# A change to a kernel

A Trainium2 kernel in Tile for eight cores. Each change is traced through the code before it is run; then its result is given, and at the end why.

## The inputs

From the reference program:

~~~python
kernel_name = 'mk_seq_preln_d1_jaxref_r4_a92396'
~~~

The reference program's inputs, by name, type and shape, before any split over the cores:

~~~text
L0_attn_x: bfloat16 [4, 2048, 256]
L0_attn_Wq: bfloat16 [256, 256]
L0_attn_Wk: bfloat16 [256, 256]
L0_attn_Wv: bfloat16 [256, 256]
L0_attn_Wo: bfloat16 [256, 256]
L0_attn_bo: bfloat16 [256]
L0_ffn_w1: bfloat16 [8, 256, 128]
L0_ffn_b1: bfloat16 [8, 128]
L0_ffn_w2: bfloat16 [8, 128, 256]
L0_ffn_b2: bfloat16 [8, 256]
L0_ffn_centroids: bfloat16 [8, 256]
L0_ffn_w_route: bfloat16 [8, 256]
~~~

## The kernel

This version passes the check below.

~~~python
import numpy as np
import ml_dtypes
import concourse.bass as bass
from concourse import mybir
from concourse.libnrt import get_dma_mask_from_physical, logical_to_physical_core_id, PhysicalAddress
BF = mybir.dt.bfloat16
F32 = mybir.dt.float32
ALU = mybir.AluOpType
ACTF = mybir.ActivationFunctionType
AX = mybir.AxisListType
NT = 16
H = 16
CHUNKS = [(0, 512), (512, 768), (768, 1024)]
def input_shard_spec():
    return {"L0_attn_x": (("core_a", "core_b"), None, None)}
def _tables():
    bf = ml_dtypes.bfloat16
    ident = np.eye(128, dtype=np.float32)
    J = np.zeros((128, 128), np.float32)
    for s in range(4):
        for d in range(16):
            for a in range(2):
                J[32 * s + 16 * a + d, 32 * s + d] = 1.0
                J[32 * s + 16 * a + d, 32 * s + 16 + d] = 1.0
    const = np.concatenate([ident, J], axis=1).astype(bf)
    inv = 1.0 / 10000.0 ** (np.arange(0, 16, 2, dtype=np.float32) / 16)
    rope = np.zeros((2, 128, 2048), np.float32)
    mask = np.zeros((2, 128, 64), np.float32)
    for p in range(2):
        pos = np.zeros(2048)
        for j in range(NT):
            i = 64 * j + np.arange(64)
            pos[128 * j:128 * j + 64] = 2 * i + p
            pos[128 * j + 64:128 * j + 128] = 2 * i + 1 - p
        ang = pos[None, :].astype(np.float32) * np.repeat(inv, 2)[:, None]
        for s in range(4):
            rope[p, 32 * s:32 * s + 16] = np.cos(ang)
            rope[p, 32 * s + 16:32 * s + 32] = np.sin(ang)
        c = np.arange(64)[None, :]
        r = np.arange(64)[:, None]
        mask[p, :64] = r <= c
        mask[p, 64:] = (r <= c) if p == 1 else (r < c)
    sel = np.zeros((8, 8, 128), np.float32)
    for e in range(8):
        sel[e, e] = 1.0
    return const, rope.astype(bf), mask.astype(bf), sel.astype(bf)
def kernel(tc, ins, outs):
    nc = tc.nc
    const_np, rope_np, mask_np, sel_np = _tables()
    const_d = nc.inline_tensor(const_np, name="const_tab")
    rope_d = nc.inline_tensor(rope_np, name="rope_tab")
    mask_d = nc.inline_tensor(mask_np, name="mask_tab")
    sel_d = nc.inline_tensor(sel_np.reshape(8, 1024), name="sel_tab")
    x = ins["L0_attn_x"]
    out = outs[0]
    sb = tc.sbuf_pool(name="sb", bufs=1)
    wk_pool = tc.sbuf_pool(name="wk", bufs=3)
    p_pool = tc.sbuf_pool(name="pp", bufs=5)
    ps_s = tc.psum_pool(name="ps_s", bufs=3)
    ps_acc = tc.psum_pool(name="ps_acc", bufs=1)
    ps_m = tc.psum_pool(name="ps_m", bufs=1)
    with sb as sb, wk_pool as wk, p_pool as pp, ps_s as ps_s, ps_acc as ps_acc, ps_m as ps_m:
        _body(tc, nc, ins, out, x, const_d, rope_d, mask_d, sel_d, sb, wk, pp, ps_s, ps_acc, ps_m)
def _body(tc, nc, ins, out, x, const_d, rope_d, mask_d, sel_d, sb, wk, pp, ps_s, ps_acc, ps_m):
    V, A, G, T, S = nc.vector, nc.scalar, nc.gpsimd, nc.tensor, nc.sync
    const = sb.tile([128, 256], BF, name="const")
    ident = const[:, 0:128]
    Jm = const[:, 128:256]
    rope = sb.tile([128, 2048], BF, name="rope")
    mask = sb.tile([128, 64], BF, name="mask")
    sel = sb.tile([8, 1024], BF, name="sel")
    xt = sb.tile([128, NT, 256], BF, name="xt")
    xh = [sb.tile([128, 4, 256], BF, name=f"xh{i}") for i in range(2)]
    XT = sb.tile([128, 2, 2048], BF, name="XT")
    KT = [sb.tile([128, 2048], BF, name=f"KT{g}") for g in range(4)]
    QT = [sb.tile([128, 1024], BF, name=f"QT{g}") for g in range(4)]
    VP = sb.tile([128, NT, H, 32], BF, name="VP")
    xres = sb.tile([128, 8, 256], BF, name="xres")
    bo_b = sb.tile([128, 256], BF, name="bo_b")
    wq = sb.tile([128, 2, 256], BF, name="wq")
    wkk = sb.tile([128, 2, 256], BF, name="wkk")
    wv = sb.tile([128, 2, 256], BF, name="wv")
    wo = sb.tile([128, 2, 256], BF, name="wo")
    WqT = sb.tile([128, 2, 4, 4, 32], BF, name="WqT")
    WkT = sb.tile([128, 2, 4, 4, 32], BF, name="WkT")
    WvT = sb.tile([128, 2, 256], BF, name="WvT")
    WoT = sb.tile([128, 2, 256], BF, name="WoT")
    w1 = sb.tile([128, 2, 8, 128], BF, name="w1")
    w2 = sb.tile([128, 8, 256], BF, name="w2")
    b1r = sb.tile([8, 128], BF, name="b1r")
    b1 = sb.tile([128, 8], F32, name="b1")
    b2 = sb.tile([8, 256], BF, name="b2")
    rc = sb.tile([8, 2, 256], BF, name="rc")
    WRT = sb.tile([128, 2, 2, 8], BF, name="WRT")
    stat = sb.tile([128, NT, 6], F32, name="stat")
    mv = sb.tile([128, NT, 2], F32, name="mv")
    vp1 = sb.tile([128, NT], F32, name="vp1")
    rstd = sb.tile([128, NT], F32, name="rstd")
    expm = sb.tile([128, 16], F32, name="expm")
    mine = sb.tile([128, 8, 256], BF, name="mine")
    land = sb.tile([128, 8, 8, 256], BF, name="land")
    res1 = sb.tile([128, 8, 256], F32, name="res1")
    gT = sb.tile([8, 1024], BF, name="gT")
    hiT = sb.tile([128, 2, 1024], BF, name="hiT")
    OTS = {q0: [sb.tile([128, q1 - q0], BF, name=f"OT{q0}_{g}") for g in range(4)] for q0, q1 in CHUNKS}
    hs = sb.tile([128, 8, 1024], BF, name="hs")
    A.dma_start(out=const[:], in_=const_d[:, :])
    A.dma_start(out=wkk[:], in_=ins["L0_attn_Wk"].rearrange("(h o) i -> o h i", h=2))
    A.dma_start(out=wq[:], in_=ins["L0_attn_Wq"].rearrange("(h o) i -> o h i", h=2))
    p_sp = S.partition_id() % 2
    xv = x[0].rearrange("(j i two) d -> two i j d", two=2, i=64)
    xr = x[0].rearrange("(t i two) d -> two i t d", two=2, i=128)
    def load_x(m):
        js = slice(4 * m, 4 * m + 4)
        S.dma_start(out=xt[0:64, js, :], in_=xv[bass.ds(p_sp, 1), :, js, :])
        S.dma_start(out=xt[64:128, js, :], in_=xv[bass.ds(1 - p_sp, 1), :, js, :])
    load_x(0)
    S.dma_start(out=rope[:, 0:512], in_=rope_d[bass.ds(p_sp, 1), :, 0:512])
    load_x(1)
    S.dma_start(out=rope[:, 512:1024], in_=rope_d[bass.ds(p_sp, 1), :, 512:1024])
    S.dma_start(out=wv[:], in_=ins["L0_attn_Wv"].rearrange("(h o) i -> o h i", h=2))
    S.dma_start(out=mask[:], in_=mask_d[bass.ds(p_sp, 1), :, :])
    load_x(2)
    S.dma_start(out=rope[:, 1024:2048], in_=rope_d[bass.ds(p_sp, 1), :, 1024:2048])
    load_x(3)
    S.dma_start(out=xres[:], in_=xr[bass.ds(p_sp, 1), :, :, :])
    S.dma_start(out=wo[:], in_=ins["L0_attn_Wo"].rearrange("(h o) i -> o h i", h=2))
    for kf in range(2):
        S.dma_start(out=w1[:, kf], in_=ins["L0_ffn_w1"].rearrange("e (k i) h -> k i e h", k=2)[kf])
    S.dma_start(out=w2[:], in_=ins["L0_ffn_w2"].rearrange("e h d -> h e d"))
    S.dma_start(out=bo_b[:], in_=ins["L0_attn_bo"][None, :].broadcast_to([128, 256]))
    S.dma_start(out=sel[:], in_=sel_d[:, :])
    S.dma_start(out=b1r[:], in_=ins["L0_ffn_b1"][:, :])
    S.dma_start(out=b2[:], in_=ins["L0_ffn_b2"][:, :])
    S.dma_start(out=rc[:, 0, :], in_=ins["L0_ffn_w_route"][:, :])
    S.dma_start(out=rc[:, 1, :], in_=ins["L0_ffn_centroids"][:, :])
    ebase = sb.tile([128, 1], F32, name="ebase")
    G.memset(ebase[:], float(np.e))
    G.memset(expm[:, 0:8], -0.5)
    G.memset(expm[:, 8:16], 0.5)
    dumi = sb.tile([128, 1], F32, name="dumi")
    A.activation(dumi[:], expm[:, 0:1], ACTF.Exp)
    half = [ps_m.tile([128, 2, 256], F32, name="m")]
    turn = [0]
    def mtile(shape, dt=F32):
        ap = half[0][0:shape[0], turn[0], :]
        turn[0] ^= 1
        if dt == BF:
            ap = ap.bitcast(BF)
        n = int(np.prod(shape[1:]))
        ap = ap[:, 0:n]
        if len(shape) == 3:
            return ap.rearrange("p (a b) -> p a b", a=shape[1])
        if len(shape) == 4:
            return ap.rearrange("p (a b c) -> p a b c", a=shape[1], b=shape[2])
        return ap
    def stile(shape, dt=F32):
        return ps_s.tile(shape, dt, name="s", tag="s")
    def prep_qk(w, WT, big):
        pt = big([128, 2, 256], BF)
        for kf in range(2):
            for oh in range(2):
                T.transpose(pt[:, kf, 128 * oh:128 * oh + 128], w[:, oh, 128 * kf:128 * kf + 128], ident)
        src = pt[:].rearrange("p k (h d) -> p (k h) d", d=16)
        dst = WT[:].rearrange("p k g s c -> p (k g s) c")
        A.copy(dst[:, :, 0:16], src)
        A.mul(dst[:, :, 16:32:2], src[:, :, 1:16:2], -1.0)
        A.copy(dst[:, :, 17:32:2], src[:, :, 0:16:2])
    def prep_plain(w, WT, big):
        pt = big([128, 2, 256], BF)
        for kf in range(2):
            for oh in range(2):
                T.transpose(pt[:, kf, 128 * oh:128 * oh + 128], w[:, oh, 128 * kf:128 * kf + 128], ident)
        V.tensor_copy(WT[:], pt[:])
    def ln_stats(m):
        js = slice(4 * m, 4 * m + 4)
        for j in range(4 * m, 4 * m + 4):
            V.bn_stats(stat[:, j, :], xt[:, j, :])
            V.bn_aggr(mv[:, j, :], stat[:, j, :])
        V.tensor_scalar_add(vp1[:, js], mv[:, js, 1], 1e-5)
        G.tensor_tensor(rstd[:, js], vp1[:, js], expm[:, 0:4], ALU.pow)
    def ln_norm(m):
        for j in range(4 * m, 4 * m + 4):
            V.tensor_scalar(xh[m % 2][:, j % 4, :], xt[:, j, :], mv[:, j, 0:1], rstd[:, j:j + 1], ALU.subtract, ALU.mult)
    def ln_T(m, h, big, eng):
        pt = big([128, 2, 2, 128], BF)
        for jj in range(2):
            for kf in range(2):
                T.transpose(pt[:, kf, jj, :], xh[m % 2][:, 2 * h + jj, 128 * kf:128 * kf + 128], ident)
        c0 = 512 * m + 256 * h
        evac(eng, XT[:, :, c0:c0 + 256], pt[:].rearrange("p k j t -> p k (j t)"))
    def evac(eng, dst, src):
        if eng == "a":
            A.copy(dst, src)
        else:
            V.tensor_copy(dst, src)
    def k_proj(g, c0, w, big):
        cs = slice(c0, c0 + w)
        ps = big([128, w])
        for kf in range(2):
            T.matmul(ps[:], WkT[:, kf, g].rearrange("p s c -> p (s c)"), XT[:, kf, cs], start=kf == 0, stop=kf == 1)
        V.tensor_tensor(KT[g][:, cs], ps[:], rope[:, cs], ALU.mult)
    def q_proj(g, c0, w, big, eng):
        js = slice(c0 // 64, (c0 + w) // 64)
        ps = big([128, w])
        xo = XT[:].rearrange("p k (j t) -> p k j t", t=128)
        for kf in range(2):
            T.matmul(ps[:], WqT[:, kf, g].rearrange("p s c -> p (s c)"), xo[:, kf, js, 0:64], start=kf == 0, stop=kf == 1)
        km = wk.tile([128, w], BF, name="qm", tag=f"qm{w}", bufs=3 if w == 256 else 1)
        ro = rope[:].rearrange("p (j t) -> p j t", t=128)[:, js, 0:64]
        V.tensor_tensor(km[:].rearrange("p (j t) -> p j t", t=64), ps[:].rearrange("p (j t) -> p j t", t=64), ro, ALU.mult)
        yield
        ps2 = big([128, w])
        T.matmul(ps2[:], Jm, km[:], start=True, stop=True)
        evac(eng, QT[g][:, c0:c0 + w], ps2[:])
    def v_proj(j, big):
        ps = big([128, 256])
        for kf in range(2):
            T.matmul(ps[:], XT[:, kf, 128 * j:128 * j + 128], WvT[:, kf, :], start=kf == 0, stop=kf == 1)
        V.tensor_copy(VP[:, j, :, 0:16], ps[:].rearrange("p (h d) -> p h d", d=16))
    def run(gen):
        for _ in gen:
            pass
    def bank_units(q0, q1):
        pieces = []
        for j in range(q1 // 64):
            qs = max(q0, 64 * j)
            pieces.append((j, qs, q1 - qs))
        units, used = [], []
        for pc in pieces:
            for i, u in enumerate(units):
                if used[i] + pc[2] <= 512:
                    u.append((pc, used[i]))
                    used[i] += pc[2]
                    break
            else:
                units.append([(pc, 0)])
                used.append(pc[2])
        return list(zip(units, used))
    acc_cur = {}
    def emit_S(q):
        (q0, q1), g, unit, used = q["chunk"], q["g"], q["unit"], q["used"]
        for j, qs, w in [u[0] for u in unit]:
            ensure(f"K{g}_{j // 4}")
        for m in range(q0 // 256, q1 // 256):
            ensure(f"Q{g}_{m}")
        tiles = [stile([128, 2, 512]) for _ in range(2)]
        for (j, qs, w), off in unit:
            for s in range(4):
                T.matmul(tiles[s // 2][:, s % 2, off:off + w], KT[g][32 * s:32 * s + 32, 128 * j:128 * j + 128],
                         QT[g][32 * s:32 * s + 32, qs:qs + w], start=True, stop=True)
        P = pp.tile([128, 4, 512], BF, name="P")
        q["P"] = P
        for t in range(2):
            A.activation(P[:, 2 * t:2 * t + 2, 0:used], tiles[t][:, :, 0:used], ACTF.Exp, scale=1.0 / 16.0)
    def emit_mask(q):
        P = q["P"]
        for (j, qs, w), off in q["unit"]:
            if 64 * j >= q["chunk"][0]:
                G.tensor_tensor(P[:, :, off:off + 64], P[:, :, off:off + 64],
                                mask[:].unsqueeze(1).broadcast_to([128, 4, 64]), ALU.mult)
    def emit_PV(q):
        (q0, q1), g, unit = q["chunk"], q["g"], q["unit"]
        for j, qs, w in [u[0] for u in unit]:
            ensure(f"V{j // 4}")
        if q["first"]:
            acc_cur["t"] = ps_acc.tile([128, 512], F32, name="acc")
        acc = acc_cur["t"]
        n = len(unit)
        for i, ((j, qs, w), off) in enumerate(unit):
            for s in range(4):
                T.matmul(acc[32 * s:32 * s + 32, qs - q0:qs - q0 + w], VP[:, j, 4 * g + s, :],
                         q["P"][:, s, off:off + w], start=q["first"] and i == 0,
                         stop=q["last"] and i == n - 1)
        if q["last"]:
            V.tensor_copy(OTS[q0][g][:, 0:q1 - q0], acc[:, 0:q1 - q0])
            if g == 3:
                done.add(f"O{q0}")
    def tok_tail(t, o, big, OT):
        pt = big([128, 4, 128], BF)
        for g in range(4):
            T.transpose(pt[:, g, :], OT[g][:, o:o + 128], ident)
        pv = pt[:].rearrange("p g (s c) -> p (g s) c", c=32)
        rec = wk.tile([128, 16, 1], F32, name="rec")
        V.reciprocal(rec[:], pv[:, :, 16:17])
        an = wk.tile([128, 16, 16], BF, name="an")
        V.tensor_tensor(an[:], pv[:, :, 0:16], rec[:].broadcast_to([128, 16, 16]), ALU.mult)
        yield
        pt2 = big([128, 2, 128], BF)
        anf = an[:].rearrange("p h d -> p (h d)")
        for kf in range(2):
            T.transpose(pt2[:, kf, :], anf[:, 128 * kf:128 * kf + 128], ident)
        aT = wk.tile([128, 2, 128], BF, name="aT")
        V.tensor_copy(aT[:], pt2[:])
        yield
        po = big([128, 256])
        for kf in range(2):
            T.matmul(po[:], aT[:, kf, :], WoT[:, kf, :], start=kf == 0, stop=kf == 1)
        x1 = res1[:, t, :]
        V.tensor_tensor(x1, po[:], x1, ALU.add)
        st2 = wk.tile([128, 6], F32, name="st2")
        mv2 = wk.tile([128, 2], F32, name="mv2")
        V.bn_stats(st2[:], x1)
        V.bn_aggr(mv2[:], st2[:])
        pin = wk.tile([128, 2], F32, name="pin")
        V.tensor_scalar_add(pin[:, 0:1], mv2[:, 1:2], 1e-5)
        V.tensor_scalar_max(pin[:, 1:2], mv2[:, 1:2], 0.0)
        pw = wk.tile([128, 2], F32, name="pw")
        G.tensor_tensor(pw[:], pin[:], expm[:, 7:9], ALU.pow)
        yield 3
        xh32 = wk.tile([128, 256], F32, name="xh32")
        V.tensor_scalar(xh32[:], x1, mv2[:, 0:1], pw[:, 0:1], ALU.subtract, ALU.mult)
        hl = wk.tile([128, 2, 256], BF, name="hl")
        G.tensor_copy(hl[:, 0, :], xh32[:])
        G.tensor_tensor(hl[:, 1, :], xh32[:], hl[:, 0, :], ALU.subtract)
        ninv = wk.tile([128, 1], F32, name="ninv")
        V.tensor_scalar(ninv[:], pw[:, 0:1], pw[:, 1:2], 16.0, ALU.mult, ALU.mult)
        V.tensor_scalar_max(ninv[:], ninv[:], 1e-12)
        V.reciprocal(ninv[:], ninv[:])
        yield 3
        pt3 = big([128, 2, 2, 128], BF)
        for hl_i in range(2):
            for kf in range(2):
                T.transpose(pt3[:, hl_i, kf, :], hl[:, hl_i, 128 * kf:128 * kf + 128], ident)
        loT = wk.tile([128, 2, 128], BF, name="loT")
        V.tensor_copy(hiT[:, :, 128 * t:128 * t + 128], pt3[:, 0])
        V.tensor_copy(loT[:], pt3[:, 1])
        yield
        pr = big([128, 16])
        for i in range(4):
            lt = hiT[:, i % 2, 128 * t:128 * t + 128] if i < 2 else loT[:, i % 2, :]
            T.matmul(pr[:], lt, WRT[:, i % 2].rearrange("p a e -> p (a e)"), start=i == 0, stop=i == 3)
        prs = wk.tile([128, 16], F32, name="prs")
        V.tensor_copy(prs[:], pr[:])
        lg = wk.tile([128, 8], F32, name="lg")
        V.scalar_tensor_tensor(lg[:], prs[:, 8:16], ninv[:], prs[:, 0:8], ALU.mult, ALU.add)
        mx = wk.tile([128, 8], F32, name="mx")
        V.max(mx[:], lg[:])
        dl = wk.tile([128, 1], F32, name="dl")
        V.tensor_tensor(dl[:], mx[:, 1:2], mx[:, 0:1], ALU.subtract)
        ed = wk.tile([128, 1], F32, name="ed")
        G.tensor_tensor(ed[:], ebase[:], dl[:], ALU.pow)
        yield 3
        ge = wk.tile([128, 2, 8], F32, name="ge")
        om = wk.tile([128, 1], F32, name="om")
        V.tensor_scalar(om[:], ed[:], -1.0, 1.0, ALU.mult, ALU.add)
        V.tensor_scalar(ge[:, 0, :], lg[:], mx[:, 0:1], om[:], ALU.is_ge, ALU.mult)
        V.tensor_scalar(ge[:, 1, :], lg[:], mx[:, 1:2], ed[:], ALU.is_ge, ALU.mult)
        V.tensor_tensor(ge[:, 0, :], ge[:, 0, :], ge[:, 1, :], ALU.add)
        sm = wk.tile([128, 1], F32, name="sm")
        V.tensor_reduce(sm[:], ge[:, 0, :], AX.X, ALU.add)
        V.reciprocal(sm[:], sm[:])
        gb = wk.tile([128, 8], BF, name="gb")
        V.tensor_scalar(gb[:], ge[:, 0, :], sm[:], None, ALU.mult)
        pg = big([8, 128], BF)
        T.transpose(pg[:], gb[:], ident)
        V.tensor_copy(gT[:, 128 * t:128 * t + 128], pg[:])
        yield
    def ffn_up(c0, w, big):
        for e in range(8):
            ph = big([128, 1024])
            for b0 in range(0, w, 512):
                n = min(512, w - b0)
                for kf in range(2):
                    T.matmul(ph[:, b0:b0 + n], w1[:, kf, e, :], hiT[:, kf, c0 + b0:c0 + b0 + n], start=kf == 0, stop=kf == 1)
            A.activation(hs[:, e, c0:c0 + w], ph[:, 0:w], ACTF.Gelu, bias=b1[:, e:e + 1])
    def gate_mul(e, c0, w, big):
        cs = slice(c0, c0 + w)
        pgb = big([128, w])
        T.matmul(pgb[:], sel[:, 128 * e:128 * e + 128], gT[:, cs], start=True, stop=True)
        V.tensor_tensor(hs[:, e, cs], hs[:, e, cs], pgb[:], ALU.mult)
    def ffn_down(t, big):
        ts = slice(128 * t, 128 * t + 128)
        po = big([128, 256])
        for e in range(8):
            T.matmul(po[:], hs[:, e, ts], w2[:, e, :], start=e == 0, stop=False)
        T.matmul(po[:], gT[:, ts], b2[:, :], start=False, stop=True)
        V.tensor_tensor(mine[:, t, :], po[:], res1[:, t, :], ALU.add)
        yield
    done = set()
    tasks = []
    def add(name, gen, deps=()):
        tasks.append((name, gen, deps))
    clock = [0]
    hold = {}
    def step_task(tk):
        try:
            hold[tk[0]] = clock[0] + (next(tk[1]) or 1)
        except StopIteration:
            tasks.remove(tk)
            done.add(tk[0])
    def bg_step(n):
        for tk in list(tasks):
            if n and all(d in done for d in tk[2]) and hold.get(tk[0], 0) <= clock[0]:
                step_task(tk)
                n -= 1
    def ensure(name):
        while name not in done:
            tk = [t for t in tasks if t[0] == name]
            if not tk:
                raise RuntimeError(name)
            for d in tk[0][2]:
                ensure(d)
            step_task(tk[0])
    def seq(*fns):
        for f in fns:
            r = f()
            if r is not None:
                yield from r
            yield
    def ln_task(m):
        for j in range(4 * m, 4 * m + 4):
            V.bn_stats(stat[:, j, :], xt[:, j, :])
            V.bn_aggr(mv[:, j, :], stat[:, j, :])
            if j % 2:
                yield
        js = slice(4 * m, 4 * m + 4)
        V.tensor_scalar_add(vp1[:, js], mv[:, js, 1], 1e-5)
        G.tensor_tensor(rstd[:, js], vp1[:, js], expm[:, 0:4], ALU.pow)
        yield 3
        ln_norm(m)
        yield
        ln_T(m, 0, mtile, "v")
        yield
        ln_T(m, 1, mtile, "v")
        yield
    def k_task(g, m):
        for h in range(2):
            k_proj(g, 512 * m + 256 * h, 256, mtile)
            yield
    def q_task(g, m):
        yield from q_proj(g, 256 * m, 256, mtile, "v")
        yield
    def v_task(m):
        for j in range(4 * m, 4 * m + 4):
            v_proj(j, mtile)
            yield
    def vset_task():
        for m in range(1, 4):
            G.memset(VP[:, 4 * m:4 * m + 4, :, 16:32], 0.0)
            G.memset(VP[:, 4 * m:4 * m + 4, :, 16:17], 1.0)
            yield
        for r in range(8):
            G.memset(land[:, r].bitcast(F32), 0.0)
            yield 2
    def prep_task():
        for t in range(8):
            G.tensor_tensor(res1[:, t, :], xres[:, t, :], bo_b[:], ALU.add)
            yield
        prep_plain(wo, WoT, mtile)
        yield
        pb = mtile([128, 8], BF)
        T.transpose(pb[:], b1r[:], ident[0:8, 0:8])
        V.tensor_copy(b1[:], pb[:])
        yield
        sq = wk.tile([8, 256], F32, name="sq", bufs=1)
        V.tensor_tensor(sq[:], rc[:, 1, :], rc[:, 1, :], ALU.mult)
        ss = wk.tile([8, 1], F32, name="ss")
        V.tensor_reduce(ss[:], sq[:], AX.X, ALU.add)
        G.tensor_tensor(ss[:], ss[:], expm[0:8, 8:9], ALU.pow)
        yield 3
        V.tensor_scalar_max(ss[:], ss[:], 1e-12)
        V.reciprocal(ss[:], ss[:])
        V.tensor_scalar(rc[:, 1, :], rc[:, 1, :], ss[:], None, ALU.mult)
        yield
        pw_ = mtile([128, 2, 2, 8], BF)
        for kf in range(2):
            for a in range(2):
                T.transpose(pw_[:, kf, a, :], rc[:, a, 128 * kf:128 * kf + 128], ident[0:8, 0:8])
        V.tensor_copy(WRT[:], pw_[:])
        yield
    def tail_task(q0, t, big):
        yield from tok_tail(t, 128 * t - q0, big, OTS[q0])
    def gate_task(e, c0, w):
        for b0 in range(c0, c0 + w, 256):
            gate_mul(e, b0, 256, mtile)
            yield
    def down_task(t):
        yield from ffn_down(t, mtile)
        yield
    quads = []
    for ch in CHUNKS:
        us = bank_units(*ch)
        for g in range(4):
            for i, (u, used) in enumerate(us):
                quads.append(dict(chunk=ch, g=g, unit=u, used=used, first=i == 0, last=i == len(us) - 1))
    with tc.manual_schedule():
        for m in range(2):
            ln_stats(m)
        G.memset(VP[:, 0:4, :, 16:32], 0.0)
        G.memset(VP[:, 0:4, :, 16:17], 1.0)
        prep_qk(wkk, WkT, stile)
        prep_qk(wq, WqT, stile)
        for m in range(2):
            ln_norm(m)
            for h in range(2):
                ln_T(m, h, stile, "a")
        done.update(["L0", "L1", "K0_0", "K0_1", "Q0_0", "Q0_1"])
        k_proj(0, 0, 512, stile)
        qg = q_proj(0, 0, 512, stile, "a")
        next(qg)
        prep_plain(wv, WvT, stile)
        k_proj(0, 512, 512, stile)
        run(qg)
        add("VS", vset_task())
        add("V0", v_task(0))
        for g in range(1, 4):
            for m in range(2):
                add(f"Q{g}_{m}", q_task(g, m))
                add(f"K{g}_{m}", k_task(g, m))
                if g == 1 and m == 0:
                    add("V1", v_task(1))
        add("L2", ln_task(2))
        add("prep", prep_task())
        for m in (2, 3):
            if m == 3:
                add("L3", ln_task(3), ["L2"])
            add(f"V{m}", v_task(m), [f"L{m}"])
            for g in range(4):
                add(f"K{g}_{m}", k_task(g, m), [f"L{m}"])
                add(f"Q{g}_{m}", q_task(g, m), [f"L{m}"])
        for q0, q1 in CHUNKS[:-1]:
            for t in range(q0 // 128, q1 // 128):
                add(f"T{t}", tail_task(q0, t, mtile), [f"O{q0}", "prep"] + ([f"T{t - 2}"] if t >= 2 else []))
        for e in range(8):
            add(f"G{e}", gate_task(e, 0, 768), ["UP"])
        for t in range(6):
            add(f"D{t}", down_task(t), [f"G{e}" for e in range(8)])
        n = len(quads)
        for i, q in enumerate(quads):
            clock[0] += 1
            if "UP" not in done and all(f"T{t}" in done for t in range(6)):
                ffn_up(0, 768, stile)
                done.add("UP")
            emit_S(q)
            if i >= 2:
                emit_mask(quads[i - 2])
            bg_step(2)
            if i >= 3:
                emit_PV(quads[i - 3])
            bg_step(1)
        for i in (n - 2, n - 1):
            emit_mask(quads[i])
        for i in (n - 3, n - 2, n - 1):
            emit_PV(quads[i])
        for t in (6, 7):
            add(f"T{t}", tail_task(768, t, stile), ["O768", "prep"])
        ensure("T6")
        ensure("T7")
        if "UP" not in done:
            for t in range(6):
                ensure(f"T{t}")
            ffn_up(0, 768, stile)
            done.add("UP")
        ffn_up(768, 256, stile)
        while tasks:
            clock[0] += 1
            bg_step(2)
        for e in range(8):
            gate_mul(e, 768, 256, stile)
        for t in (6, 7):
            run(ffn_down(t, stile))
    with tc.collective(replica_groups=[list(range(8))], shared_outs=[land[:]], sems=1) as cc:
        for arm in tc.SwitchCoreId([mybir.EngineType.Pool]):
            r = arm.logical % 8
            base = arm.logical - r
            phys0 = logical_to_physical_core_id(base, arm.node_id_4)
            dst = PhysicalAddress.from_phys(phys0, node_id=arm.node_id_4)
            cc.remote_dma(land[:, r], mine[:], remote_sem=cc.sems[0], pid=dst.pnc, routing_id=dst.rid,
                          dma_engine_mask=get_dma_mask_from_physical(int(arm) % 128, phys0))
            if r == 0:
                n = 0
                for k in range(8):
                    ph = logical_to_physical_core_id(base + k, arm.node_id_4)
                    n += bin(get_dma_mask_from_physical(ph, phys0)).count("1")
                cc.wait_inc(cc.sems[0], n, acquire=[land[:]])
    for r in range(8):
        ov = out[r // 2].rearrange("(t i two) d -> two i t d", i=128, two=2)[r % 2]
        eng = S if r % 2 else A
        eng.dma_start(out=ov, in_=land[:, r])
~~~

## The check

Each version is built for the chip and then run in the instruction-level simulator with its race detector on. The run must end, and the outputs must be finite and agree with the reference within bounds. A version can fail by a data race, a semaphore race, a deadlock, NaN or inf, wrong values, a read of memory that it has not written, or a refusal by the build. The simulator fills memory that was never written with NaN and refuses most reads of bytes that still belong to an earlier tile. Tile gives a tile its slot at its first write; tiles of one tag take their slots in the order in which the code first writes them, while other ready work may be reordered; a deadlock over slots is found when the kernel is built.

## Change 1, to the kernel above

~~~diff
--- before.py
+++ after.py
@@ -55,8 +55,8 @@
     out = outs[0]
     sb = tc.sbuf_pool(name="sb", bufs=1)
     wk_pool = tc.sbuf_pool(name="wk", bufs=3)
-    p_pool = tc.sbuf_pool(name="pp", bufs=5)
-    ps_s = tc.psum_pool(name="ps_s", bufs=3)
+    p_pool = tc.sbuf_pool(name="pp", bufs=8)
+    ps_s = tc.psum_pool(name="ps_s", bufs=1)
     ps_acc = tc.psum_pool(name="ps_acc", bufs=1)
     ps_m = tc.psum_pool(name="ps_m", bufs=1)
     with sb as sb, wk_pool as wk, p_pool as pp, ps_s as ps_s, ps_acc as ps_acc, ps_m as ps_m:
@@ -154,8 +154,27 @@
         if len(shape) == 4:
             return ap.rearrange("p (a b c) -> p a b c", a=shape[1], b=shape[2])
         return ap
+    SP = ps_s.tile([128, 6, 512], F32, name="s")
+    lane = [0, 0]
+    def view(ap, shape, dt):
+        if dt == BF:
+            ap = ap.bitcast(BF)
+        ap = ap[0:shape[0], 0:int(np.prod(shape[1:]))]
+        if len(shape) == 3:
+            return ap.rearrange("p (a b) -> p a b", a=shape[1])
+        if len(shape) == 4:
+            return ap.rearrange("p (a b c) -> p a b c", a=shape[1], b=shape[2])
+        return ap
     def stile(shape, dt=F32):
-        return ps_s.tile(shape, dt, name="s", tag="s")
+        k = lane[0]
+        lane[0] = (k + 1) % 3
+        return view(SP[:, 2 * k:2 * k + 2, :].rearrange("p a b -> p (a b)"), shape, dt)
+    def unit_tile():
+        k = lane[1]
+        lane[1] = (k + 1) % 3
+        if k == 2:
+            return SP[:, 4:6, :].rearrange("p a (b c) -> p (a b) c", b=2), (0, 2, 1, 3)
+        return SP[:, 0:4, 256 * k:256 * k + 256], (0, 1, 2, 3)
     def prep_qk(w, WT, big):
         pt = big([128, 2, 256], BF)
         for kf in range(2):
@@ -225,11 +244,14 @@
         pieces = []
         for j in range(q1 // 64):
             qs = max(q0, 64 * j)
-            pieces.append((j, qs, q1 - qs))
+            while qs < q1:
+                w = min(256, q1 - qs) if (q1 - qs) % 256 == 0 or q1 - qs < 256 else (q1 - qs) % 256
+                pieces.append((j, qs, w))
+                qs += w
         units, used = [], []
         for pc in pieces:
             for i, u in enumerate(units):
-                if used[i] + pc[2] <= 512:
+                if used[i] + pc[2] <= 256:
                     u.append((pc, used[i]))
                     used[i] += pc[2]
                     break
@@ -238,25 +260,25 @@
                 used.append(pc[2])
         return list(zip(units, used))
     acc_cur = {}
-    def emit_S(q):
+    def emit_S(q, warm):
         (q0, q1), g, unit, used = q["chunk"], q["g"], q["unit"], q["used"]
         for j, qs, w in [u[0] for u in unit]:
             ensure(f"K{g}_{j // 4}")
-        for m in range(q0 // 256, q1 // 256):
-            ensure(f"Q{g}_{m}")
-        tiles = [stile([128, 2, 512]) for _ in range(2)]
+            for m in range(qs // 256, (qs + w - 1) // 256 + 1):
+                ensure(f"Q{g}_{m}")
+        q["P"] = pp.tile([128, 4, 256], BF, name="P")
+        st, order = unit_tile()
+        for _ in range(warm):
+            T.matmul(st[:, 0, :], ident, XT[:, 0, 0:256], start=True, stop=True)
         for (j, qs, w), off in unit:
-            for s in range(4):
-                T.matmul(tiles[s // 2][:, s % 2, off:off + w], KT[g][32 * s:32 * s + 32, 128 * j:128 * j + 128],
+            for s in order:
+                T.matmul(st[:, s, off:off + w], KT[g][32 * s:32 * s + 32, 128 * j:128 * j + 128],
                          QT[g][32 * s:32 * s + 32, qs:qs + w], start=True, stop=True)
-        P = pp.tile([128, 4, 512], BF, name="P")
-        q["P"] = P
-        for t in range(2):
-            A.activation(P[:, 2 * t:2 * t + 2, 0:used], tiles[t][:, :, 0:used], ACTF.Exp, scale=1.0 / 16.0)
+        A.activation(q["P"][:, :, 0:used], st[:, :, 0:used], ACTF.Exp, scale=1.0 / 16.0)
     def emit_mask(q):
         P = q["P"]
         for (j, qs, w), off in q["unit"]:
-            if 64 * j >= q["chunk"][0]:
+            if 64 * j == qs:
                 G.tensor_tensor(P[:, :, off:off + 64], P[:, :, off:off + 64],
                                 mask[:].unsqueeze(1).broadcast_to([128, 4, 64]), ALU.mult)
     def emit_PV(q):
@@ -307,7 +329,7 @@
         V.tensor_scalar_max(pin[:, 1:2], mv2[:, 1:2], 0.0)
         pw = wk.tile([128, 2], F32, name="pw")
         G.tensor_tensor(pw[:], pin[:], expm[:, 7:9], ALU.pow)
-        yield 3
+        yield 5
         xh32 = wk.tile([128, 256], F32, name="xh32")
         V.tensor_scalar(xh32[:], x1, mv2[:, 0:1], pw[:, 0:1], ALU.subtract, ALU.mult)
         hl = wk.tile([128, 2, 256], BF, name="hl")
@@ -317,7 +339,7 @@
         V.tensor_scalar(ninv[:], pw[:, 0:1], pw[:, 1:2], 16.0, ALU.mult, ALU.mult)
         V.tensor_scalar_max(ninv[:], ninv[:], 1e-12)
         V.reciprocal(ninv[:], ninv[:])
-        yield 3
+        yield 5
         pt3 = big([128, 2, 2, 128], BF)
         for hl_i in range(2):
             for kf in range(2):
@@ -340,7 +362,7 @@
         V.tensor_tensor(dl[:], mx[:, 1:2], mx[:, 0:1], ALU.subtract)
         ed = wk.tile([128, 1], F32, name="ed")
         G.tensor_tensor(ed[:], ebase[:], dl[:], ALU.pow)
-        yield 3
+        yield 5
         ge = wk.tile([128, 2, 8], F32, name="ge")
         om = wk.tile([128, 1], F32, name="om")
         V.tensor_scalar(om[:], ed[:], -1.0, 1.0, ALU.mult, ALU.add)
@@ -417,7 +439,7 @@
         js = slice(4 * m, 4 * m + 4)
         V.tensor_scalar_add(vp1[:, js], mv[:, js, 1], 1e-5)
         G.tensor_tensor(rstd[:, js], vp1[:, js], expm[:, 0:4], ALU.pow)
-        yield 3
+        yield 5
         ln_norm(m)
         yield
         ln_T(m, 0, mtile, "v")
@@ -458,7 +480,7 @@
         ss = wk.tile([8, 1], F32, name="ss")
         V.tensor_reduce(ss[:], sq[:], AX.X, ALU.add)
         G.tensor_tensor(ss[:], ss[:], expm[0:8, 8:9], ALU.pow)
-        yield 3
+        yield 5
         V.tensor_scalar_max(ss[:], ss[:], 1e-12)
         V.reciprocal(ss[:], ss[:])
         V.tensor_scalar(rc[:, 1, :], rc[:, 1, :], ss[:], None, ALU.mult)
@@ -532,16 +554,16 @@
             if "UP" not in done and all(f"T{t}" in done for t in range(6)):
                 ffn_up(0, 768, stile)
                 done.add("UP")
-            emit_S(q)
-            if i >= 2:
-                emit_mask(quads[i - 2])
-            bg_step(2)
+            emit_S(q, 1)
             if i >= 3:
-                emit_PV(quads[i - 3])
+                emit_mask(quads[i - 3])
             bg_step(1)
-        for i in (n - 2, n - 1):
+            if i >= 5:
+                emit_PV(quads[i - 5])
+            bg_step(1)
+        for i in range(n - 3, n):
             emit_mask(quads[i])
-        for i in (n - 3, n - 2, n - 1):
+        for i in range(n - 5, n):
             emit_PV(quads[i])
         for t in (6, 7):
             add(f"T{t}", tail_task(768, t, stile), ["O768", "prep"])
~~~

### Trace

1. Hunks in order.
- Pools: `pp` goes from 5 to 8 bufs; `ps_s` goes from 3 bufs to 1.
- `SP` is one `[128, 6, 512]` F32 tile. `stile` becomes a two-bank view of it, and `unit_tile` a four-by-256 view.
- `bank_units`: pieces and units are at most 256 wide.
- `emit_S`: Q ensured per piece, a warm matmul, matmuls in `order`, one exp, `P` now `[128, 4, 256]`.
- `emit_mask`: condition becomes `64 * j == qs`.
- Several `yield 3` become `yield 5`.
- Main loop: mask lags by 3, PV by 5, two `bg_step(1)` calls.

2. Space. `SP` is 6 × 2 KiB = 6 banks; `acc` has one and `m` one, so 8 of 8 are used. `P` was 5 × 4 KiB and is 8 × 2 KiB, a shrink of 4 KiB.

3. Views. `SP[:, 2 * k:2 * k + 2, :]` merges to 1024 contiguous floats, 2048 after the BF bitcast. The largest users are `[128, 1024]` F32 and `[128, 2, 2, 128]` BF, and both fit. The callers index the result just as they index the AP from `mtile`. For k=2, `"p a (b c) -> p (a b) c"` merges strides 512 and 256 cleanly. The exp reads `[128, 4, used]`, which is a legal three-dimensional ScalarE PSUM read.

4. Pieces. Chunk (0, 512): j=0 gives (0,256),(256,256); j=1 has 448 left, 448 % 256 = 192, giving (64,192),(256,256); j=7 gives (448,64). Middle chunk (512, 768): j=0..8 give 256 each, then 192, 128, 64. Last chunk: j=15 gives (960,64). No piece crosses a 256 column, so the `Q{g}_{m}` ensured is the one read. Columns 0:`used` are packed with no gap, so the exp reads only written columns.

5. Does the mask still hit exactly the diagonal? For j below the chunk, `qs = q0 > 64 * j`; for second pieces `qs > 64 * j`; for the diagonal's first piece they are equal. It is the same set as before.

6. Is the PV accumulation still right? Only piece (0, q0, 256) of the first unit has `start`. In chunk 0 columns 256:512 are first written without it. The Trainium skill's PSUM page states that a first matmul clears the whole bank for each quadrant it writes, and that a matmul without the flag overwrites where the bit is clear. Each s starts its own quadrant, so column 256 onward overwrites and later pieces add. Sums remain correct.

7. Slots of `P`. At trip i, quads i-5 to i are alive: six tiles against 8 slots. The epilogue masks n-3..n-1 and runs PV n-5..n-1, which covers everything left over, and each mask precedes its PV. `qm256` has 3 slots; `bg_step` prefers the earliest ready task and now takes two steps a clock, not three, so about two `km` can be open plus one under `ensure`. Tail tasks are chained by `T{t - 2}`, so two are open. `yield 5` only delays a step; `while tasks` advances `clock` and drains the rest. No slot cycle appears.

8. ScalarE against TensorE in shared banks. Unit 0 holds banks 0-3 columns 0:256, unit 1 the same banks columns 256:512. While exp reads unit 0, unit 1's matmuls target the same banks. All are accesses to one tile, `SP`, and Tile orders any same-bank pair of different engines within a tensor. That costs overlap but is ordered. The `stile` views in banks 0-5 are covered likewise.

9. The warm matmul. `ident` is 128×128, `XT[:, 0, 0:256]` was written by `ln_T(0, 0, ...)`, and the output `st[:, 0, :]` is 256 wide inside one bank. It uses all row groups, so every following 32-row matmul shares rows with it. Its values are overwritten by s=0 up to `used`, since the exp stops there.

10. TensorE against TensorE. The S matmuls contract over `KT[g][32 * s:32 * s + 32, ...]`, so s is the row tile, and the outputs cover all 128 partitions. Before, `tiles[s // 2][:, s % 2, ...]` gave each s its own 2 KiB bank. For k=0 and k=1, `SP[:, 0:4, ...]` puts row tile s in bank s, including across the two units, so one bank sees one row tile there.

11. For k=2, `SP[:, 4:6, :]` splits each bank in two: s=0 and s=1 lie in bank 4, s=2 and s=3 in bank 5. The first such quad is i=2. Issue order is `(0, 2, 1, 3)`: s0 to bank 4, s2 to bank 5, s1 to bank 4, s3 to bank 5. With w=256, one matmul streams for about 107 ns warm, while the skill's TensorE page puts starts of different row tiles about 4 ns apart. So s1 starts long before s0 has finished, and both write the same four quadrants of bank 4.

12. Does a line order s0 before s1? Both are on TensorE, so Tile gives queue order only, which it declares insufficient across row tiles into one bank. The skill's PSUM page reports exactly this pair, two TensorE writes from different row tiles into one bank and quadrant, as raising the collision. The interleaved order inserts one matmul on other rows, bank 5, which holds back nothing. No wait sits between them. Disjoint columns do not help, because the bank is the unit.

13. Remaining places. `view` for K=8 matmuls (`gate_mul` through `stile`) has one row tile per bank. PV matmuls are column tiles with K=128 in separate quadrants. No semaphore code changed.

14. Weighing. Shapes, masks, accumulation, slots and coverage close. The one open fault is step 11: every third quad writes bank 4 from row tiles 0 and 1, and bank 5 from 2 and 3, unordered. It is met at quad 2, on every schedule. The forecast is a PSUM bank conflict. The doubt is whether the detector treats matmuls on one queue as ordered; in that case nothing else found would stop the version.

Verdict before the run: it fails with a data race (chance of passing: 36 in 100).

### Result

The version failed with a data race.

~~~text
concourse.bass_interp.WorkerRaceCondition: Worker process crashed during simulation: 1 (exit code 1), 2 (exit code 1), 3 (exit code 1), 4 (exit code 1), 5 (exit code 1), 6 (exit code 1), 7 (exit code 1), 8 (exit code 1)
Worker 1 raised bass_rust.PsumBankConflict: PSUM bank conflict (core 0): PE WRITE(s_205) and the earlier PE WRITE(s_205) both use PSUM bank 4, partitions 0-31, and nothing orders them: the earlier instruction is PE instruction #102 and engine PE is only synchronized with PE instructions through #94. PSUM collision: two Tensor Engine matmuls from different row tiles (stationary operands at SBUF partitions 0 and 32, tiling mode 32x128) write the same PSUM bank quadrant (partitions 0-127 and 0-127) without ordering. The PE array runs different row tiles of one tiling mode concurrently; on trn2 th [cut]
Prior Instruction I-315 :  PE Matmult out=[dt.float32@s_205_set+2048:[[3072, 128], [1, 192]]] in=[dt.bfloat16@QT0_124_set+64:[[1024, 32], [1, 192]], dt.bfloat16@KT0_120_set+128:[[2048, 32], [1, 128]]] start_tensor_calc=True stop_tensor_calc=True tile_size=(32, 128) tile_position=(0, 0) ldweights=False  layer=timed_kernel
Current Instruction I-317 :  PE Matmult out=[dt.float32@s_205_set+2304:[[3072, 128], [1, 192]]] in=[dt.bfloat16@QT0_124_set+32832:[[1024, 32], [1, 192]], dt.bfloat16@KT0_120_set+65664:[[2048, 32], [1, 128]]] start_tensor_calc=True stop_tensor_calc=True tile_size=(32, 128) tile_position=(32, 0) ldweights=False  layer=timed_kernel
Prior Instruction Traceback:
File "kernel.py", line 63, in kernel
_body(tc, nc, ins, out, x, const_d, rope_d, mask_d, sel_d, sb, wk, pp, ps_s, ps_acc, ps_m)
File "kernel.py", line 557, in _body
emit_S(q, 1)
File "kernel.py", line 275, in emit_S
T.matmul(st[:, s, off:off + w], KT[g][32 * s:32 * s + 32, 128 * j:128 * j + 1
~~~

## Trying a fix

Step 11 found this fault: PSUM bank 4 of `SP` takes I-315 at offset 2048 (row tile 0) and I-317 at 2304 (row tile 32), both 192 wide. A repair can keep one row tile of the S matmuls per bank; dropping the third view also clears bank 5's same slip.

~~~diff
--- before.py
+++ after.py
@@ -172,7 +172,5 @@
     def unit_tile():
         k = lane[1]
-        lane[1] = (k + 1) % 3
-        if k == 2:
-            return SP[:, 4:6, :].rearrange("p a (b c) -> p (a b) c", b=2), (0, 2, 1, 3)
+        lane[1] = (k + 1) % 2
         return SP[:, 0:4, 256 * k:256 * k + 256], (0, 1, 2, 3)
     def prep_qk(w, WT, big):
~~~

Units now alternate between the two column halves of banks 0-3, with row tile s always in bank s. Banks 4 and 5 stay with `stile`, whose K=8 products come after exps that already ordered the row tiles. Space and `P` lifetimes are unchanged; reuse of a half is closer but waits for its exp under Tile's bank tracking. The remaining risk is a later fault that the early stop hid, such as in the tail or slot rotation; steps 4 to 7 make that unlikely. Chance of passing: 84 in 100.

The patched version passed the check.

The run confirms that the third view was the only fault that stopped the check; the patched version was not run on a chip. The patch cures it. It gives up the third lane and the `(0, 2, 1, 3)` order: consecutive units now always share banks 0-3, so each unit's matmuls wait for the exp of the unit before. The forecast names that wait only for reuse of a half. The code shows no other place to mend.

## Why change 1 failed

The rule, from the Trainium skill's PSUM page: different row tiles may not write one bank and quadrant at once. In the starting kernel `tiles[s // 2][:, s % 2, ...]` gave each head its own bank. On a chip the pair is a real fault: the page reports error 1004 at four or more columns and silently wrong sums at one or two.

The trace in hindsight. The forecast of the failure was right, and steps 11 and 12 decided it. Step 11's "With w=256, one matmul streams for about 107 ns" does not fit the quad it names: that quad opens with j=1, w=192, so about 80 ns warm; the overlap remains. Step 7's "about two `km` can be open" was a guess, not a count. Its "Tail tasks are chained by `T{t - 2}`" holds only for T2 to T5: T6 and T7 are added with `["O768", "prep"]` alone and run one after the other under `ensure`, so a third tail could be open if T4 and T5 were unfinished. The result settles step 14's doubt: the detector does not treat matmuls on one queue as ordered across row tiles of one tiling mode that write one bank and quadrant. The patched version keeps the change's masks, pieces, accumulation and `P` slots and ran to the end, which bears out the conclusions of steps 5 to 7 for the check.

To carry over. When a change repacks the outputs of row-tiled matmuls into fewer PSUM banks, list the row tile and tiling mode of each writer per bank and quadrant; two different row tiles of one tiling mode need an ordering beyond the TensorE queue, even at disjoint columns or with a matmul on other rows between them.
